# A change to a kernel

A Trainium2 kernel in Tile. Each change is traced through the code before it is run; then its result is given, and at the end why.

## The inputs

From the reference program:

~~~python
kernel_name = 'mk_sandwich_d1_jaxref_r8_cf1b76'
~~~

The reference program's inputs, by name, type and shape:

~~~text
L0_attn_x: float32 [16, 256, 256]
L0_attn_W_Q: float32 [16, 256, 128]
L0_attn_W_K: float32 [16, 256, 128]
L0_attn_W_V: float32 [16, 256, 128]
L0_attn_W_O: float32 [16, 128, 256]
L0_attn_b_Q: float32 [16, 128]
L0_attn_b_K: float32 [16, 128]
L0_attn_b_V: float32 [16, 128]
L0_attn_b_O: float32 [256]
L0_ffn_gate_W_packed: int32 [2048, 128]
L0_ffn_gate_scales: float32 [2048, 8]
L0_ffn_up_W_packed: int32 [2048, 128]
L0_ffn_up_scales: float32 [2048, 8]
L0_ffn_down_W_packed: int32 [256, 1024]
L0_ffn_down_scales: float32 [256, 64]
~~~

## The kernel

This version passes the check below. Parts that the changes do not touch are left out, as marked.

~~~python
import math
from collections import deque
from contextlib import ExitStack
import concourse.bass as bass
import concourse.tile as tile
from concourse import mybir
from concourse._compat import with_exitstack
from concourse.masks import make_identity
# ... lines 9 to 14 stand in the diff
P = 128
NT = B * S
TB = 512
NBLK = NT // TB
NG = 8
BIG = 1.0e30
EPS = 1e-5
@with_exitstack
def kernel_body(
    ctx: ExitStack,
    tc: tile.TileContext,
    x: bass.AP,
    wq: bass.AP,
    wk: bass.AP,
    wv: bass.AP,
    wo: bass.AP,
# ... lines 31 to 41 left out
):
    nc = tc.nc
    qscale = -1.0 / math.sqrt(E)
    const = ctx.enter_context(tc.tile_pool(name="const", bufs=1))
    wp = ctx.enter_context(tc.tile_pool(name="w", bufs=2))
    work = ctx.enter_context(tc.tile_pool(name="work", bufs=2))
    small = ctx.enter_context(tc.tile_pool(name="small", bufs=3))
    dram = ctx.enter_context(tc.tile_pool(name="dram", bufs=1, space=bass.MemoryType.DRAM))
    ps = ctx.enter_context(tc.tile_pool(name="ps", bufs=1, space=bass.MemoryType.PSUM))
    def f(ap):
        return ap.bitcast(F32)
    ident = const.tile([P, P], F32, name="ident")
    make_identity(nc, ident)
# ... lines 55 to 58 left out
        compare_op=ALU.is_ge, fill=BIG, base=0, channel_multiplier=1,
    )
    mhalf = const.tile([P, 4], F32, name="mhalf")
    nc.gpsimd.memset(mhalf, -0.5)
    bqk = const.tile([P, 3, H], F32, name="bqk")
    bqs = const.tile([P, H], F32, name="bqs")
    boT = const.tile([P, 2], F32, name="boT")
    x1d = dram.tile([NT, D], F32, name="x1d")
    XT = {}
    ready = set()
    queue = [None]
    def dma(dst, src):
        if queue[0] is None:
            queue[0] = nc.sync.dma_start(dst, src).ins
            return
# ... lines 74 to 87 stand in the diff
            ins = op(dst, *args, **kw)
        last[ins.ins.engine] = ins.ins
# ... lines 90 to 110 stand in the diff
        return False
    def add(jobs, job):
        jobs.append([job, 0])
    def overdue(time):
# ... lines 115 to 127 stand in the diff
                if jobs is not splits:
                    for e in range(2):
                        credit[e] -= spent[e] - before[e]
    def finish(jobs):
        while jobs:
            step(jobs, True)
            overdue(now[0] + 2)
    def await_(found, key, jobs):
        while key not in found:
            step(jobs, True)
    def half(t, b, hf):
        r = b * TB + hf * S
        return t[r : r + S, :].rearrange("(t p) d -> p t d", p=P)
    def ln_stats(srcs):
        n = len(srcs)
        st = small.tile([P, 4, 6], F32, tag="st", name="st")
        mv = small.tile([P, 4, 2], F32, tag="mv", name="mv")
        rs = small.tile([P, 4], F32, tag="rs", name="rs")
        for t in range(n):
            run(nc.vector.bn_stats, st[:, t, :], srcs[t])
            if t % 2:
                yield
        for t in range(n):
            run(nc.vector.bn_aggr, mv[:, t, :], st[:, t, :])
        run(nc.vector.tensor_scalar, rs[:, :n], mv[:, :n, 1], EPS, None, ALU.add)
        run(nc.gpsimd.tensor_tensor, rs[:, :n], rs[:, :n], mhalf[:, :n], ALU.pow)
        yield
        return mv, rs
    def pairs_of_h(ap, out):
        return ap.rearrange("p (two h) -> p two h" if out else "p (h two) -> p two h", two=2)
    def ln_apply(dst, src, mv, rs, t):
        spent[1] += D
# ... lines 160 to 171 stand in the diff
        return work.tile([P, 4, D], F32, tag="wide", name=name, bufs=4)
    def spread(hop, tr):
        to = hop.rearrange("(k j) a n -> a j k n", k=4)
        for a in range(4):
            dma(to[a], tr[32 * a : 32 * (a + 1)])
    def turn_tokens(hop, xn):
        tr = wide("xtr").rearrange("p a b -> p (a b)").rearrange("p (k m i) -> p k m i", k=4, m=8)
        for kt in range(2):
            run(
                nc.vector.transpose,
                tr[:, :, 4 * kt : 4 * kt + 4, :].rearrange("p k t i -> p t k i"),
                xn[:, :, kt * P : (kt + 1) * P].rearrange("p t (k j) -> p t k j", k=4),
            )
            yield 1 + kt
        spread(hop, tr.rearrange("p k m i -> p k (m i)"))
        yield -3
    def split_tokens(key, hop):
        xr = wide("xr")
        dma(xr, hop)
        yield -5
        xr = xr.rearrange("p a (m i) -> p m a i", m=8)
        xt = work.tile([P, 2, 2, TB], F32R, tag="xT", name="xT", bufs=4)
        for kt in range(2):
            src = xr[:, 4 * kt : 4 * kt + 4]
            hi, lo = (xt[:, h, kt, :].rearrange("p (t a i) -> p t a i", t=4, a=4) for h in range(2))
            run(nc.scalar.copy, hi, src)
            run(nc.gpsimd.tensor_tensor, lo, src, f(hi), ALU.subtract)
            yield
        XT[key] = xt
        ready.add(key)
    def ln1(b):
        xs = [x_load(x, b, hf) for hf in range(2)]
        yield -4
        mv, rs = yield from ln_stats([xs[hf][:, t, :] for hf in range(2) for t in range(2)])
        xn = wide("xn")
        for t in range(4):
            ln_apply(xn[:, t, :], xs[t // 2][:, t % 2, :], mv, rs, t)
            yield
# ... lines 210 to 245 stand in the diff
    def w_raw(g, n):
        src = {"q": wq, "k": wk, "v": wv, "o": wo}[n]
        raw = work.tile([P, 512], F32, tag="raw", name=f"raw{n}", bufs=6)
        dma(raw, src[g])
        RAW[g, n] = raw
    def w_tile(n):
        return wp.tile([P, 2, 1024 if n == "v" else 512], F32R, tag=f"w{n}", name=f"w{n}", bufs=2)
    def w_view(w):
        return w.rearrange("p s (k c) -> p s k c", k=2)
    HALF = {}
    def w_split(p, n):
        raw = RAW.pop((p, n)).rearrange("p (k c) -> p k c", k=2)
        key, done = p, True
        if n == "v":
            key, done = p // 2, p % 2
            w = HALF.pop(key) if done else w_tile(n)
            if not done:
                HALF[key] = w
            wv_ = w_view(w)[:, :, :, (p % 2) * 256 : (p % 2 + 1) * 256]
        else:
            w = w_tile(n)
            wv_ = w_view(w)
        c = qscale if n == "q" else 1.0
        run(nc.scalar.activation, wv_[:, 0], raw, AF.Copy, scale=c)
        if n in "vo":
            run(nc.gpsimd.tensor_tensor, wv_[:, 1], raw, f(wv_[:, 0]), ALU.subtract)
        else:
            run(nc.vector.scalar_tensor_tensor, wv_[:, 1], raw, c, f(wv_[:, 0]), ALU.mult, ALU.subtract)
        ahead = p + (2 if n == "v" else 1)
        if ahead < NG:
            w_raw(ahead, n)
        if done:
            W[key, n] = w_view(w)
            late.append((now[0] + 2, w_keep, (key, n, w)))
# ... lines 280 to 282 left out
    def split(p, n):
        w_split(p, n)
        yield
# ... lines 286 to 301 left out
    MOVING_LAST = ((0, 0), (1, 0), (0, 1))
    STATIONARY_LAST = ((0, 0), (0, 1), (1, 0))
    def mm3(o, terms, passes=STATIONARY_LAST, start=True, stop=True, shared=False):
        todo = [(lhs(a), rhs(c)) for lhs, rhs in terms for a, c in passes]
        for i, (lhs, rhs) in enumerate(todo):
            run(
                nc.tensor.matmul, o, lhs, rhs, start=start and i == 0, stop=stop and i == len(todo) - 1, skip_group_check=shared
            )
    units = [(b, g, j) for b in range(NBLK) for g in range(NG) for j in range(2)]
    N = len(units)
    pairs = [(b, g) for b in range(NBLK) for g in range(NG)]
    Q, K, V, PR, TR, HOP, PT, PH, Z, PO = {}, {}, {}, {}, {}, {}, {}, {}, {}, {}
    def st_qk(i):
        b, g, j = units[i]
        h = 2 * g + j
        await_(ready, (1, b), urgent)
        await_(W, (i // 2, "k"), splits)
        await_(W, (i // 2, "q"), splits)
        xt = XT[1, b]
        wk_, wq_ = W[i // 2, "k"], W[i // 2, "q"]
        cols = slice(j * E, (j + 1) * E)
        pk = ps.tile([P, TB], F32, tag="pk", name="pk")
        mm3(pk, [(lambda a, kt=kt: wk_[:, a, kt, cols], lambda c, kt=kt: xt[:, c, kt, :]) for kt in range(2)], MOVING_LAST)
        kh = work.tile([P, TB], F32R, tag="kh", name="kh")
        kl = work.tile([P, TB], F32R, tag="kl", name="kl")
        kr = work.tile([P, 2, P], F32, tag="kr", name="kr")
        bias = bqk[:, 1, h : h + 1]
        run(nc.scalar.activation, kh, pk, AF.Identity, bias=bias)
        run(nc.scalar.activation, kr, pk.rearrange("p (a c) -> p a c", a=2)[:, :, 0:P], AF.Identity, bias=bias)
        run(nc.vector.scalar_tensor_tensor, kl, pk, bias, f(kh), ALU.add, ALU.subtract)
        K[i] = (kh, kl, kr)
        pq = ps.tile([P, TB], F32, tag="pq", name="pq")
        mm3(pq, [(lambda a, kt=kt: wq_[:, a, kt, cols], lambda c, kt=kt: xt[:, c, kt, :]) for kt in range(2)], MOVING_LAST)
        qh = work.tile([P, 2, P], F32R, tag="qh", name="qh")
        ql = work.tile([P, 2, P], F32R, tag="ql", name="ql")
        qr = work.tile([P, 2, P], F32, tag="qr", name="qr")
# ... lines 338 to 345 stand in the diff
        await_(W, (w, "v"), splits)
        xt, wt = XT[1, w // (NG // 2)], W[w, "v"]
        pv = ps.tile([P, 4 * E], F32, tag="pv", name="pv")
        tok = slice(bi * S + hf * P, bi * S + hf * P + P)
        mm3(pv, [(lambda a, kt=kt: xt[:, a, kt, tok], lambda c, kt=kt: wt[:, c, kt, :]) for kt in range(2)])
        if hf == 0:
            if bi == 0:
                V[w] = [
# ... lines 354 to 363 stand in the diff
        pr = work.tile([P, 3, 2, P], F32, tag="pr", name="pr")
        mn = small.tile([P, 2, 2], F32, tag="mn", name="mn")
        sm = small.tile([P, 2, 2], F32, tag="sm", name="sm")
        rc = small.tile([P, 2, 2], F32, tag="rc", name="rc")
        parts = ((0, slice(0, 1)), (1, slice(1, 3)))
        scb = []
        for bi in range(2):
            sc = ps.tile([P, 3 * P], F32, tag="sc", name="sc", bufs=2)
            ks = slice(bi * S, (bi + 1) * S)
            run(nc.tensor.matmul, sc[:, 0:P], qr[:, bi, :], kr[:, bi, :], start=True, stop=True)
            mm3(sc[:, P:], [(lambda a: (qh, ql)[a][:, bi, :], lambda c: (kh, kl)[c][:, ks])])
            for q, cs in ((0, slice(0, P)), (1, slice(P, 3 * P))):
                run(
                    nc.vector.tensor_tensor_reduce,
                    sc[:, cs], sc[:, cs], mask[:, 2 * P - (cs.stop - cs.start) :], scale=1.0, scalar=3.0e38,
                    op0=ALU.add, op1=ALU.min, accum_out=mn[:, bi, q : q + 1],
                )
# ... lines 381 to 395 stand in the diff
                    ALU.mult, ALU.mult,
                )
        PR[u] = pr
# ... lines 399 to 410 stand in the diff
        spread(HOP[u], TR.pop(u).rearrange("p k m i -> p k (m i)"))
    def st_b(u):
        pt = work.tile([P, 4, 6, 32], F32, tag="pt", name="pt")
        dma(pt.rearrange("p a m i -> p a (m i)"), HOP.pop(u))
        PT[u] = pt
    def st_p(u):
        pt = PT.pop(u).rearrange("p a m i -> p m a i")
        ph = work.tile([P, 2, 2, P], F32R, tag="ph", name="ph")
# ... lines 419 to 427 stand in the diff
        ph, pl, pd = PH.pop(u)
        vh, vl, vr = V[u // 4]
        e = slice(u % 4 * E, (u % 4 + 1) * E)
        pz = ps.tile([P, TB], F32, tag="pz", name="pz")
        for bi in range(2):
            o = pz[:, bi * S : (bi + 1) * S]
            mm3(o, [(lambda a: (vh, vl)[a][:, bi, e], lambda c: (ph, pl)[c][:, :, bi, :])], MOVING_LAST, stop=False)
            run(nc.tensor.matmul, o[:, P:], vr[:, bi, e], pd[:, bi, :], start=False, stop=True)
# ... lines 436 to 443 stand in the diff
        await_(W, (p, "o"), splits)
        w = W[p, "o"]
        z = [Z[2 * p + j] for j in range(2)]
        if g == 0:
            PO[b, dh] = ps.tile([P, TB], F32, tag=f"po{dh}", name="po")
        po = PO[b, dh]
        cols = slice(dh * P, (dh + 1) * P)
        mm3(
            po, [(lambda a, j=j: w[:, a, j, cols], lambda c, j=j: z[j][c]) for j in range(2)], MOVING_LAST,
            start=g == 0, stop=g == NG - 1, shared=True,
        )
# ... lines 455 to 461 stand in the diff
        return wide("oback").rearrange("p a b -> p (a b)").rearrange("p (a h t j) -> p a h t j", a=4, h=2, t=4)
    def back(tr, dh, src):
        return run(
            nc.vector.transpose, tr[:, :, dh].rearrange("p a t j -> p t a j"),
            src.rearrange("p (t a j) -> p t a j", t=4, a=4),
        )
    def back_load(tr):
        hop = dram.tile([P, 4, 2 * P], F32, tag="ohop", name="ohop", bufs=2)
        spread(hop, tr.rearrange("p a h t j -> p a (h t j)"))
        yield -3
        o = wide("o")
        dma(o, hop)
        yield -5
        o = o.rearrange("p k (h t j) -> p t h k j", h=2, t=4)
        return [o[:, t] for t in range(4)]
    def cols4(ap):
        return ap.rearrange("p (h k j) -> p h k j", h=2, k=4)
    HOP2 = {}
    def mid(b, oT):
        tr = back_tile()
        for dh in range(2):
            back(tr, dh, oT[:, dh])
            yield 1 + dh
        o = yield from back_load(tr)
        xs = [x_load(x, b, hf) for hf in range(2)]
        xt = [xs[t // 2][:, t % 2, :] for t in range(4)]
        mv, rs = yield from ln_stats(o)
        att = wide("att")
        for t in range(4):
            ln_apply(cols4(att[:, t, :]), o[t], mv, rs, t)
            yield
        for hf in range(2):
            run(nc.gpsimd.tensor_tensor, xs[hf], xs[hf], att[:, 2 * hf : 2 * hf + 2, :], ALU.add)
            yield
        mv, rs = yield from ln_stats(xt)
        for hf in range(2):
            dma(half(x1d, b, hf), xs[hf])
        xn = wide("xn")
        for t in range(4):
            ln_apply(pairs_of_h(xn[:, t, :], True), pairs_of_h(xt[t], False), mv, rs, t)
            yield
        HOP2[b] = dram.tile([P, 4, 2 * P], F32, name=f"xhop{b}")
        yield from turn_tokens(HOP2[b], xn)
        ready.add((0, b))
# ... lines 506 to 526 stand in the diff
        if then:
# ... lines 528 to 624 stand in the diff
    def end_now(b, oT, tags):
        fa = wide("fa")
        for hf in range(2):
# ... lines 628 to 668 stand in the diff
        odd = i % 2 == 1
        if p >= 0 and not odd and p < len(pairs):
            b, g = pairs[p]
            if g == 0 and b + 1 < NBLK:
                add(urgent, ln1(b + 1))
            if b == 0 and g == 7:
                pieces = [(fg, n) for fg in range(NG) for n in "gud"]
# ... lines 676 to 683 stand in the diff
            st_o(p - 1, i % 2)
        slot()
        if i + 4 < N:
            st_qk(i + 4)
        if 0 <= i + 3 < N:
            st_t(i + 3)
        if 0 <= i < N:
            st_z(i)
        if i + 4 < N:
            st_v(i + 4)
        if 0 <= i + 2 < N:
            st_b(i + 2)
        if 0 <= i + 3 < N:
            st_w(i + 3)
        for pn, n in ((p + 1, "o"), (p + 5, "v")) if odd else ((p + 3, "k"), (p + 3, "q")):
            if pn > {"o": -1, "v": 2}.get(n, 0):
                w_get(pn, n)
# ... lines 701 to 735 stand in the diff
    import numpy as np
    import concourse.bacc as bacc
    from concourse.bass_utils import run_bass_kernel_spmd
    a = {n.removeprefix("L0_"): np.asarray(v) for n, v in inputs.items()}
    def heads(w):
        return w.reshape(NG, 2, 2, P, E).transpose(0, 3, 2, 1, 4).reshape(NG, P, 512)
    def rows(w):
        return w.reshape(NG, P, 2, P).transpose(0, 3, 2, 1).reshape(NG, P, 256)
    def row_scales(s):
        return s.reshape(NG, P, 2, 8).transpose(0, 3, 2, 1).reshape(NG, 8, 256)
    laid = {
        "x": a["attn_x"].reshape(NT, D),
        "wq": heads(a["attn_W_Q"]),
        "wk": heads(a["attn_W_K"]),
        "wv": heads(a["attn_W_V"]),
        "wo": a["attn_W_O"].reshape(NG, 2, E, D).transpose(0, 2, 1, 3).reshape(NG, P, 512),
# ... lines 752 to 763 left out
    arrays, args = {}, []
    for name, v in laid.items():
        v = np.ascontiguousarray(v)
        arrays[f"in_{name}"] = v
        args.append(nc.dram_tensor(f"in_{name}", v.shape, mybir.dt.from_np(v.dtype), kind="ExternalInput").ap())
    for i, (shape, dtype) in enumerate(_OUTS):
# ... lines 770 to 775 left out
~~~

## The check

Each version is built for the chip and then run in the instruction-level simulator with its race detector on. The run must end, and the outputs must be finite and agree with the reference within bounds. A version can fail by a data race, a semaphore race, a deadlock, NaN or inf, wrong values, a read of memory that it has not written, or a refusal by the build. The simulator fills memory that was never written with NaN and refuses most reads of bytes that still belong to an earlier tile. Tile gives a tile its slot at its first write; tiles of one tag take their slots in the order in which the code first writes them, while other ready work may be reordered; a deadlock over slots is found when the kernel is built. The race detector takes semaphore waits and drains, with what follows from them, as order. Queue order serves between TensorE's matmuls and transposes, except in the row-tile case below; on another engine it does not order a compute instruction's write after an earlier compute instruction's read, whatever the distance. It also counts as data races, when nothing orders them, two engines on one PSUM bank and 32-partition quadrant, reads included; two matmuls from different row tiles of one tiling mode into one bank and quadrant; and two Pool instructions in which different Q7 cores both read or both write the same 16 partitions, the cores being counted from each operand's start partition. A wait on an engine's compute instruction covers its earlier compute instructions. Most reads of SBUF or PSUM bytes last written under another tensor's name are refused, padding included.

## Change 1, to the kernel above

~~~diff
--- before.py
+++ after.py
@@ -9,6 +9,7 @@
 F32 = mybir.dt.float32
 F32R = mybir.dt.float32r
 I32 = mybir.dt.int32
+BF16 = mybir.dt.bfloat16
 AF = mybir.ActivationFunctionType
 ALU = mybir.AluOpType
 B, S, D, H, E, FF = 16, 256, 256, 16, 128, 2048
@@ -74,14 +75,13 @@
         with tc.issue_after(queue[0]):
             queue[0] = nc.sync.dma_start(dst, src).ins
     last = {}
-    strict = [False]
     spent = [0, 0]
     def run(op, dst, *args, **kw):
         if op.__self__ in (nc.vector, nc.gpsimd):
             cols = max(math.prod(ap.shape[1:]) for ap in (dst, args[0]))
+            if op == nc.vector.tensor_scalar:
+                cols //= 2
             spent[op.__self__ is nc.gpsimd] += 100 + cols
-        if not strict[0]:
-            return op(dst, *args, **kw)
         with ExitStack() as behind:
             for m in last.values():
                 behind.enter_context(tc.issue_after(m))
@@ -90,21 +90,14 @@
         return ins
     urgent, behind, splits, idle = deque(), deque(), deque(), deque()
     now = [0]
-    marks = {}
     late = deque()
-    def front(ins):
-        marks[ins.ins.engine] = ins.ins
     def step(jobs, force=False):
         while jobs and (force or jobs[0][1] <= now[0]):
-            with ExitStack() as after:
-                if not strict[0]:
-                    for m in marks.values():
-                        after.enter_context(tc.issue_after(m))
-                try:
-                    wait = next(jobs[0][0]) or 1
-                except StopIteration:
-                    jobs.popleft()
-                    continue
+            try:
+                wait = next(jobs[0][0]) or 1
+            except StopIteration:
+                jobs.popleft()
+                continue
             jobs[0][1] = now[0] + abs(wait)
             if wait > 0:
                 return True
@@ -115,13 +108,13 @@
         while late and late[0][0] <= time:
             _, do, args = late.popleft()
             do(*args)
-    share = [480, 480]
+    share = [480, 560]
     credit = [0, 0]
     def slot():
         now[0] += 1
         overdue(now[0])
         for e in range(2):
-            credit[e] = min(credit[e] + share[e], 2 * share[e])
+            credit[e] = min(credit[e] + share[e], 4 * share[e])
         for jobs in (urgent, splits, behind, idle):
             before = list(spent)
             if (jobs is splits or min(credit) > 0) and step(jobs):
@@ -160,12 +153,15 @@
         run(nc.gpsimd.tensor_scalar, dst, src, mv[:, t, 0:1], rs[:, t : t + 1], ALU.subtract, ALU.mult)
     def ln_shift(mv, rs, n):
         nb = small.tile([P, 4], F32, tag="nb", name="nb")
-        nc.vector.scalar_tensor_tensor(nb[:, :n], mv[:, :n, 0], -1.0, rs[:, :n], ALU.mult, ALU.mult)
+        run(nc.vector.scalar_tensor_tensor, nb[:, :n], mv[:, :n, 0], -1.0, rs[:, :n], ALU.mult, ALU.mult)
         return nb
     def ln_apply_act(dst, src, nb, rs, t):
-        nc.scalar.activation(dst, src, AF.Identity, bias=nb[:, t : t + 1], scale=rs[:, t : t + 1])
-    def x_load(src, b, hf):
-        xs = work.tile([P, 2, D], F32, tag="xs", name="xs", bufs=4)
+        run(nc.scalar.activation, dst, src, AF.Identity, bias=nb[:, t : t + 1], scale=rs[:, t : t + 1])
+    def x_load(src, b, hf, tag=None):
+        if tag:
+            xs = work.tile([P, 3, D], F32, tag=tag, name="xs")[:, 0:2]
+        else:
+            xs = work.tile([P, 2, D], F32, tag="xs", name="xs", bufs=4)
         dma(xs, half(src, b, hf))
         return xs
     def wide(name):
@@ -210,36 +206,38 @@
         hop = dram.tile([P, 4, 2 * P], F32, tag="xhop", name="xhop", bufs=2)
         yield from turn_tokens(hop, xn)
         yield from split_tokens((1, b), hop)
-    def to_xT(b, hf, xn, tag):
-        tp = ps.tile([P, 2, S], F32, tag=tag, name="tpx")
-        for kt in range(2):
-            for t in range(2):
-                nc.tensor.transpose(
-                    tp[:, kt, t * P : (t + 1) * P], xn[:, t, kt * P : (kt + 1) * P], ident
-                )
-        if hf == 0:
-            XT[1, b] = work.tile([P, 2, 2, TB], F32R, tag="xT", name="xT", bufs=4)
-        cols = slice(hf * S, (hf + 1) * S)
-        hi, lo = XT[1, b][:, 0, :, cols], XT[1, b][:, 1, :, cols]
-        nc.scalar.copy(hi, tp)
-        return nc.vector.tensor_tensor(lo, tp, f(hi), ALU.subtract)
-    def ln1_now(b):
-        xs = [x_load(x, b, hf) for hf in range(2)]
-        yield
-        mvrs = [None, None]
+    def first_tokens():
+        xs = [x_load(x, 0, hf) for hf in range(2)]
+        yield
+        stats = []
         for hf in range(2):
-            mvrs[hf] = yield from ln_stats([xs[hf][:, t, :] for t in range(2)])
+            stats.append((yield from ln_stats([xs[hf][:, t, :] for t in range(2)])))
+        w_split(0, "k")
         xn = wide("xn")
+        nb = ln_shift(*stats[1], 2)
+        for t in range(2):
+            mv, rs = stats[0]
+            run(
+                nc.vector.tensor_scalar,
+                xn[:, t, :], xs[0][:, t, :], mv[:, t, 0:1], rs[:, t : t + 1], ALU.subtract, ALU.mult,
+            )
+        for t in range(2):
+            ln_apply_act(xn[:, 2 + t, :], xs[1][:, t, :], nb, stats[1][1], t)
+        w_split(0, "q")
+        xt = XT[1, 0] = work.tile([P, 2, 2, TB], F32R, tag="xT", name="xT", bufs=4)
         for hf in range(2):
-            for t in range(2):
-                mv, rs = mvrs[hf]
-                nc.vector.tensor_scalar(
-                    xn[:, 2 * hf + t, :], xs[hf][:, t, :], mv[:, t, 0:1], rs[:, t : t + 1], ALU.subtract, ALU.mult
-                )
-        w_split(0, "k")
-        for hf in range(2):
-            front(to_xT(b, hf, xn[:, 2 * hf : 2 * hf + 2, :], ("pk", "pq")[hf]))
-        ready.add((1, b))
+            tp = ps.tile([P, 2, S], F32, tag=("pk", "pq")[hf], name="tpx")
+            for kt in range(2):
+                for t in range(2):
+                    run(
+                        nc.tensor.transpose,
+                        tp[:, kt, t * P : (t + 1) * P], xn[:, 2 * hf + t, kt * P : (kt + 1) * P], ident,
+                    )
+            cols = slice(hf * S, (hf + 1) * S)
+            hi, lo = xt[:, 0, :, cols], xt[:, 1, :, cols]
+            run(nc.scalar.copy, hi, tp)
+            run(nc.vector.tensor_tensor, lo, tp, f(hi), ALU.subtract)
+        ready.add((1, 0))
     W = {}
     RAW = {}
     WD = {}
@@ -338,8 +336,8 @@
         bias = bqs[:, h : h + 1]
         pq2 = pq.rearrange("p (a c) -> p a c", a=2)
         run(nc.scalar.activation, qh, pq2[:, :, P:], AF.Identity, bias=bias)
-        front(run(nc.scalar.activation, qr, pq2[:, :, 0:P], AF.Identity, bias=bias))
-        front(run(nc.vector.scalar_tensor_tensor, ql, pq2[:, :, P:], bias, f(qh), ALU.add, ALU.subtract))
+        run(nc.scalar.activation, qr, pq2[:, :, 0:P], AF.Identity, bias=bias)
+        run(nc.vector.scalar_tensor_tensor, ql, pq2[:, :, P:], bias, f(qh), ALU.add, ALU.subtract)
         Q[i] = (qh, ql, qr)
     def st_v(k):
         w, (hf, bi) = k // 4, divmod(k % 4, 2)
@@ -354,10 +352,10 @@
                     work.tile([P, 2, 4 * E], t, tag=n, name=n) for t, n in ((F32R, "vh"), (F32R, "vl"), (F32, "vr"))
                 ]
             vh, vl, _ = V[w]
-            front(run(nc.scalar.copy, vh[:, bi], pv))
-            front(run(nc.vector.tensor_tensor, vl[:, bi], pv, f(vh[:, bi]), ALU.subtract))
+            run(nc.scalar.copy, vh[:, bi], pv)
+            run(nc.vector.tensor_tensor, vl[:, bi], pv, f(vh[:, bi]), ALU.subtract)
         else:
-            front(run(nc.scalar.copy, V[w][2][:, bi], pv))
+            run(nc.scalar.copy, V[w][2][:, bi], pv)
     def st_s(u):
         qh, ql, qr = Q.pop(u)
         kh, kl, kr = K.pop(u)
@@ -381,15 +379,13 @@
             scb.append(sc.rearrange("p (a c) -> p a c", a=3))
         for bi in range(2):
             for q, cs in parts:
-                front(
-                    run(
+                run(
                         nc.scalar.activation, pr[:, cs, bi, :], scb[bi][:, cs, :], AF.Exp,
                         bias=mn[:, bi, q : q + 1], scale=-1.0, accum_out=sm[:, bi, q : q + 1],
                     )
-                )
         slot()
         for bi in range(2):
-            front(run(nc.vector.reciprocal, rc[:, bi, :], sm[:, bi, :]))
+            run(nc.vector.reciprocal, rc[:, bi, :], sm[:, bi, :])
             for q, cs in parts:
                 run(
                     nc.gpsimd.tensor_scalar, pr[:, cs, bi, :], pr[:, cs, bi, :], rc[:, bi, q : q + 1], 1.0,
@@ -399,12 +395,10 @@
     def st_t(u):
         pr = PR.pop(u)
         tr = work.tile([P, 4, 6, 32], F32, tag="tr", name="tr")
-        front(
-            run(
+        run(
                 nc.vector.transpose,
                 tr.rearrange("p k m i -> p m k i"), pr.rearrange("p c b (k j) -> p (c b) k j", k=4)
             )
-        )
         TR[u] = tr
     def st_w(u):
         HOP[u] = dram.tile([P, 4, 6 * 32], F32, tag="hop", name="hop", bufs=4)
@@ -419,9 +413,9 @@
         pl = work.tile([P, 2, 2, P], F32R, tag="pl", name="pl")
         pd = work.tile([P, 2, P], F32, tag="pd", name="pd")
         four = [t.rearrange("p c b (a i) -> p (c b) a i", a=4) for t in (ph, pl)]
-        front(run(nc.scalar.copy, four[0], pt[:, 0:4]))
+        run(nc.scalar.copy, four[0], pt[:, 0:4])
         run(nc.gpsimd.tensor_tensor, four[1], pt[:, 0:4], f(four[0]), ALU.subtract)
-        front(run(nc.scalar.copy, pd.rearrange("p b (a i) -> p b a i", a=4), pt[:, 4:6]))
+        run(nc.scalar.copy, pd.rearrange("p b (a i) -> p b a i", a=4), pt[:, 4:6])
         PH[u] = (ph, pl, pd)
     def st_z(u):
         b, g, j = units[u]
@@ -436,8 +430,8 @@
         zh = work.tile([P, TB], F32R, tag="zh", name="zh", bufs=3)
         zl = work.tile([P, TB], F32R, tag="zl", name="zl", bufs=3)
         bias = bqk[:, 2, 2 * g + j : 2 * g + j + 1]
-        front(run(nc.scalar.activation, zh, pz, AF.Identity, bias=bias))
-        front(run(nc.vector.scalar_tensor_tensor, zl, pz, bias, f(zh), ALU.add, ALU.subtract))
+        run(nc.scalar.activation, zh, pz, AF.Identity, bias=bias)
+        run(nc.vector.scalar_tensor_tensor, zl, pz, bias, f(zh), ALU.add, ALU.subtract)
         Z[u] = (zh, zl)
     def st_o(p, dh):
         b, g = pairs[p]
@@ -455,7 +449,7 @@
         if g == NG - 1:
             if dh == 0:
                 PO[b] = wide("oT").rearrange("p a b -> p (a b)").rearrange("p (h n) -> p h n", h=2)
-            front(run(nc.scalar.activation, PO[b][:, dh], po, AF.Identity, bias=boT[:, dh : dh + 1]))
+            run(nc.scalar.activation, PO[b][:, dh], po, AF.Identity, bias=boT[:, dh : dh + 1])
             if dh == 1:
                 add(behind, mid(b, PO.pop(b)))
     def back_tile():
@@ -506,21 +500,20 @@
     FW = {}
     FD = {}
     FSRC = {"g": (gp, gs), "u": (up, us), "d": (dp, ds)}
-    def f_tile(n):
-        return wp.tile([P, 2, 2, 256], F32R, tag=f"f{n}", name=f"w{n}", bufs=2)
     LD = {}
-    def f_temp(dtype, name):
-        return work.tile([P, 2, 256], dtype, tag="raw", name=name, bufs=6)
     def f_load(g, n):
         psrc, ssrc = FSRC[n]
-        ld = f_temp(F32, "ld")
+        ld = work.tile([P, 2, 256], F32, tag="raw", name="ld", bufs=6)
         pk, sc = ld[:, 0, :].bitcast(I32), ld[:, 1, :]
         dma(pk, psrc[g])
         dma(sc, ssrc[g].unsqueeze(1).to_broadcast([8, 16, 256]))
         LD[g, n] = pk, sc
     def f_make(g, n, then):
         pk, sc = LD.pop((g, n))
-        c, sg, t, v = f_temp(I32, "codes"), f_temp(F32, "sg"), f_temp(F32, "t"), f_temp(F32, "v")
+        def small_tile(dtype, name):
+            return work.tile([P, 2, 256], dtype, tag="code", name=name, bufs=3)
+        c = work.tile([P, 2, 256], I32, tag="raw", name="codes", bufs=6)
+        sg, t, v = small_tile(BF16, "sg"), small_tile(BF16, "t"), small_tile(BF16, "v")
         run(nc.vector.tensor_scalar, c[:, 0, :], pk, 15, None, ALU.bitwise_and)
         run(nc.vector.tensor_scalar, c[:, 1, :], pk, 4, 15, ALU.arith_shift_right, ALU.bitwise_and)
         yield
@@ -528,97 +521,216 @@
             f_load(*then)
         run(nc.vector.tensor_scalar, sg, c, 8.0, -2.0, ALU.is_ge, ALU.mult)
         run(nc.vector.tensor_scalar, c, c, 7, None, ALU.bitwise_and)
-        yield
-        run(nc.vector.tensor_scalar, t, c, 4.0, 0.5, ALU.max, ALU.mult)
-        run(nc.vector.scalar_tensor_tensor, v, c, 0.5, t, ALU.mult, ALU.add)
-        yield
-        run(nc.vector.tensor_scalar, t, c, 6.0, 8.0, ALU.max, ALU.subtract)
-        run(nc.gpsimd.tensor_tensor, v, v, t, ALU.add)
+        run(nc.vector.tensor_scalar, t, c, 2.0, 8.0, ALU.mult, ALU.subtract)
+        yield
+        run(nc.vector.scalar_tensor_tensor, v, c, 0.5, t, ALU.mult, ALU.max)
+        run(nc.vector.scalar_tensor_tensor, v, c, 2.0, v, ALU.subtract, ALU.max)
         yield
         run(nc.vector.scalar_tensor_tensor, v, sg, 1.0, v, ALU.add, ALU.mult)
-        run(nc.gpsimd.tensor_tensor, v, v, sc.unsqueeze(1).to_broadcast([P, 2, 256]), ALU.mult)
-        yield
-        w = f_tile(n) if strict[0] else w_view(w_tile("kqo"["gud".index(n)]))
-        run(nc.scalar.copy, w[:, 0], v)
-        run(nc.gpsimd.tensor_tensor, w[:, 1], v, f(w[:, 0]), ALU.subtract)
+        scb = sc.unsqueeze(1).to_broadcast([P, 2, 256])
+        if n == "d":
+            full = work.tile([P, 2, 256], F32, tag="raw", name="full", bufs=6)
+            w = f_tile(n)
+            run(nc.gpsimd.tensor_tensor, full, v, scb, ALU.mult)
+            yield
+            run(nc.scalar.copy, w[:, 0], full)
+            run(nc.gpsimd.tensor_tensor, w[:, 1], full, f(w[:, 0]), ALU.subtract)
+        else:
+            full = work.tile([P, 8, P], F32, tag="eight", name="full", bufs=1)
+            run(nc.gpsimd.tensor_tensor, full[:, 0:4].rearrange("p (k c) n -> p k (c n)", k=2), v, scb, ALU.mult)
+            yield
+            a11, a21, a12, a22, s1, s2, s3, s4 = (full[:, m] for m in range(8))
+            for o, l, r, op in (
+                (s1, a21, a22, ALU.add), (s2, s1, a11, ALU.subtract), (s3, a11, a21, ALU.subtract),
+                (s4, a12, s2, ALU.subtract),
+            ):
+                run(nc.gpsimd.tensor_tensor, o, l, r, op)
+            yield
+            w = f_tile("u")
+            run(nc.scalar.copy, w[:, 0], full)
+            run(nc.gpsimd.tensor_tensor, w[:, 1, 0:4], full[:, 0:4], f(w[:, 0, 0:4]), ALU.subtract)
+            yield
+            run(nc.gpsimd.tensor_tensor, w[:, 1, 4:8], full[:, 4:8], f(w[:, 0, 4:8]), ALU.subtract)
         late.append((now[0] + 2, f_keep, (g, n, w)))
         yield
+    def f_tile(n):
+        if n == "d":
+            return wp.tile([P, 2, 2, 256], F32R, tag="fd", name="wd", bufs=2)
+        if n == "g":
+            return wp.tile([P, 2, 1024], F32R, tag="wv", name="wg", bufs=2).rearrange("p s (m c) -> p s m c", m=8)
+        return wp.tile([P, 2, 8, P], F32R, tag="fs", name="wu", bufs=2)
     def f_keep(g, n, w):
-        FD[g, n] = dram.tile([P, 2, 2, 256], F32, name=f"f{n}{g}")
+        FD[g, n] = dram.tile(list(w.shape), F32, name=f"f{n}{g}")
         dma(FD[g, n], f(w))
-    def f_get(sb, g, n):
-        if sb < NBLK // 2:
+    def f_get(k, n):
+        sb, g = divmod(k, NG)
+        if sb < NSB:
             while (g, n) not in FD:
                 step(idle, True)
                 overdue(now[0] + 2)
             w = f_tile(n)
             dma(f(w), FD[g, n])
-            FW[sb, g, n] = w
+            FW[k, n] = w
+    NSB = NBLK // 2
+    NGRP = NSB * NG
+    X = {}
     I = {}
-    def st_gu(q, c):
-        sb, g, bb = parts[q]
-        b = 2 * sb + bb
-        await_(ready, (2, b), urgent)
-        for n in "gu":
-            await_(FW, (sb, g, n), idle)
-        xt = XT[2, b]
-        wg, wu = FW[sb, g, "g"], FW[sb, g, "u"]
-        cols = slice(c * P, (c + 1) * P)
-        pg = ps.tile([P, TB], F32, tag=("pk", "pq")[c], name="pg")
-        mm3(pg, [(lambda a, kt=kt: wg[:, a, kt, cols], lambda s, kt=kt: xt[:, s, kt, :]) for kt in range(2)], MOVING_LAST)
-        pu = ps.tile([P, TB], F32, tag="sc", name="pu", bufs=2)
-        mm3(pu, [(lambda a, kt=kt: wu[:, a, kt, cols], lambda s, kt=kt: xt[:, s, kt, :]) for kt in range(2)], MOVING_LAST)
-        ge = work.tile([P, TB], F32, tag="kh", name="ge")
-        nc.scalar.activation(ge, pg, AF.Gelu_apprx_tanh)
-        it = work.tile([P, TB], F32, tag="kl", name="it")
-        nc.vector.tensor_tensor(it, pu, ge, ALU.mult)
-        th, tl, bufs = (("zh", "zl", 3), ("ph", "pl", 2))[c]
-        ih = work.tile([P, TB], F32R, tag=th, name="ih", bufs=bufs)
-        il = work.tile([P, TB], F32R, tag=tl, name="il", bufs=bufs)
-        front(nc.scalar.copy(ih, it))
-        front(nc.vector.tensor_tensor(il, it, f(ih), ALU.subtract))
-        I[q, c] = (ih, il)
+    def x_ops(sb):
+        xr = []
+        for b in (2 * sb, 2 * sb + 1):
+            xr.append(wide("xr"))
+            dma(xr[-1], HOP2[b])
+            yield -1
+        yield -5
+        def block(kt, bb):
+            return xr[bb].rearrange("p a (m i) -> p m a i", m=8)[:, 4 * kt : 4 * kt + 4]
+        def four(ap):
+            return ap.rearrange("p (t a i) -> p t a i", t=4, a=4)
+        ops = X[sb] = {}
+        def put(name, hi, lo, src):
+            run(nc.scalar.copy, four(hi), src)
+            run(nc.gpsimd.tensor_tensor, four(lo), src, f(four(hi)), ALU.subtract)
+            ops[name] = hi, lo
+        def pair():
+            t = work.tile([P, 2, 2, TB], F32R, tag="xT", name="xT", bufs=4)
+            return [(t[:, 0, k], t[:, 1, k]) for k in range(2)]
+        def less(o, a, b):
+            run(nc.gpsimd.tensor_tensor, o, a, b, ALU.subtract)
+        x11, x12, x21, x22 = block(0, 0), block(0, 1), block(1, 0), block(1, 1)
+        p1, p2 = pair()
+        put("11", *p1, x11)
+        yield
+        put("21", *p2, x21)
+        yield
+        t1, t3, t4 = x11, x12, x21
+        less(t1, x12, x11)
+        yield
+        less(t3, x22, x12)
+        yield
+        t2 = four(sb_tile("raw", "xsum", 6))
+        less(t2, x22, t1)
+        yield
+        p1, p2 = pair()
+        put("t2", *p1, t2)
+        yield
+        less(t4, t2, x21)
+        yield
+        put("t1", *p2, t1)
+        yield
+        w = w_tile("k")
+        put("t3", w[:, 0], w[:, 1], t3)
+        yield
+        w = w_tile("q")
+        put("22", w[:, 0], w[:, 1], x22)
+        yield
+        hi = work.tile([P, TB], F32R, tag="ph", name="xh")
+        lo = work.tile([P, TB], F32R, tag="pl", name="xl")
+        put("t4", hi, lo, t4)
+        yield
+    def sb_tile(tag, name, bufs):
+        return work.tile([P, TB], F32, tag=tag, name=name, bufs=bufs)
+    class Two:
+        def __init__(self, k, n):
+            self.k, self.n = k, n
+            self.w = FW[k, n]
+            self.tag = "pk" if n == "g" else "pq"
+        def product(self, bank, slot_, op, start):
+            sb = self.k // NG
+            while sb not in X or op not in X[sb]:
+                step(idle if idle and sb else behind, True)
+                overdue(now[0] + 2)
+            hl = X[sb][op]
+            mm3(bank, [(lambda a: self.w[:, a, slot_], lambda c: hl[c])], MOVING_LAST, start=start, shared=True)
+        def copy(self, bank, tag, bufs=2):
+            t = sb_tile(tag, "part", bufs)
+            run(nc.scalar.copy, t, bank)
+            return t
+        def done(self, c, bb, a, op, b, engine=None):
+            t = sb_tile("raw", "sum", 6)
+            run((engine or nc.vector).tensor_tensor, t, a, b, op)
+            if self.n == "g":
+                run(nc.scalar.activation, t, t, AF.Gelu_apprx_tanh)
+                GE[self.k, c, bb] = t
+            else:
+                run(nc.vector.tensor_tensor, t, t, GE.pop((self.k, c, bb)), ALU.mult)
+                tag, pool = (("vh", work), ("vl", work), ("vr", work), ("wo", wp))[2 * bb + c]
+                i = pool.tile([P, 2, TB], F32R, tag=tag, name="inter", bufs=2)
+                run(nc.scalar.copy, i[:, 0], t)
+                run(nc.vector.tensor_tensor, i[:, 1], t, f(i[:, 0]), ALU.subtract)
+                I[self.k, c, bb] = i
+        def m1(self):
+            self.a = ps.tile([P, TB], F32, tag=self.tag, name="pa")
+            self.product(self.a, 0, "11", True)
+            self.m1_ = self.copy(self.a, "kh")
+        def m2(self):
+            d = ps.tile([P, TB], F32, tag="sc", name="pd2", bufs=2)
+            self.product(d, 2, "21", True)
+            self.done(0, 0, d, ALU.add, self.m1_)
+        def m6(self):
+            self.product(self.a, 5, "t2", False)
+            self.u2 = self.copy(self.a, "kl")
+        def m5(self):
+            self.f = ps.tile([P, TB], F32, tag="sc", name="pf", bufs=2)
+            self.product(self.f, 4, "t1", True)
+            self.m5_ = self.copy(self.f, "zh", 3)
+        def m7(self):
+            self.product(self.a, 6, "t3", False)
+            self.u3 = self.copy(self.a, "zl", 3)
+            self.done(1, 1, self.u3, ALU.add, self.m5_, nc.gpsimd)
+        def m3(self):
+            self.product(self.f, 7, "22", False)
+            self.done(0, 1, self.f, ALU.add, self.u2)
+        def m4(self):
+            e = ps.tile([P, TB], F32, tag=self.tag, name="pe")
+            self.product(e, 3, "t4", True)
+            self.done(1, 0, self.u3, ALU.subtract, e)
+    GE = {}
+    GRP = {}
+    def part(k, name):
+        if k < NGRP:
+            for n in "gu":
+                if (k, n) not in GRP:
+                    GRP[k, n] = Two(k, n)
+                getattr(GRP[k, n], name)()
     ACC = {}
     X1 = {}
-    def st_d(q, halves, cs=(0, 1)):
-        sb, g, bb = parts[q]
+    def st_d(k, bb, dh):
+        if not 0 <= k < NGRP:
+            return
+        sb, g = divmod(k, NG)
         b = 2 * sb + bb
-        await_(FW, (sb, g, "d"), idle)
-        w = FW[sb, g, "d"]
+        w = FW[k, "d"]
         tags = (("po0", "po1"), ("pv", "pz"))[bb]
-        for dh in halves:
-            if g == 0 and 0 in cs:
-                ACC[b, dh] = ps.tile([P, TB], F32, tag=tags[dh], name="pd")
-            po = ACC[b, dh]
-            cols = slice(dh * P, (dh + 1) * P)
-            mm3(
-                po, [(lambda a, k=k: w[:, a, k, cols], lambda s, k=k: I[q, k][s]) for k in cs], MOVING_LAST,
-                start=g == 0 and 0 in cs, stop=g == NG - 1 and 1 in cs, shared=True,
-            )
-            if g == NG - 1 and 1 in cs:
-                if sb < NBLK // 2 - 1:
-                    if dh == 0:
-                        ACC[b] = back_tile()
-                    front(back(ACC[b], dh, po))
-                    if dh == 1:
-                        add(urgent, end(b, ACC.pop(b)))
-                else:
-                    if dh == 0:
-                        ACC[b] = wide("oT").rearrange("p a b -> p (a b)").rearrange("p (h n) -> p h n", h=2)
-                    front(nc.scalar.copy(ACC[b][:, dh], po))
-                    if dh == 1:
-                        add(urgent, end_now(b, ACC.pop(b), tags))
+        if g == 0:
+            ACC[b, dh] = ps.tile([P, TB], F32, tag=tags[dh], name="pd")
+        po = ACC[b, dh]
+        cols = slice(dh * P, (dh + 1) * P)
+        mm3(
+            po, [(lambda a, c=c: w[:, a, c, cols], lambda s, c=c: I[k, c, bb][:, s]) for c in range(2)], MOVING_LAST,
+            start=g == 0, stop=g == NG - 1, shared=True,
+        )
+        if g == NG - 1:
+            if sb < NSB - 1:
+                if dh == 0:
+                    ACC[b] = back_tile()
+                back(ACC[b], dh, po)
+                if dh == 1:
+                    add((urgent, behind)[bb], end(b, ACC.pop(b)))
+            else:
+                if dh == 0:
+                    ACC[b] = wide("oT").rearrange("p a b -> p (a b)").rearrange("p (h n) -> p h n", h=2)
+                run(nc.scalar.copy, ACC[b][:, dh], po)
+                if dh == 1:
+                    add(urgent, end_now(b, ACC.pop(b), tags))
     def end(b, tr):
         o = yield from back_load(tr)
         mv, rs = yield from ln_stats(o)
         nb = ln_shift(mv, rs, 4)
         yield
-        fa = wide("fa")
         for t in range(4):
-            ln_apply_act(cols4(fa[:, t, :]), o[t], nb, rs, t)
-            yield
-        for hf in range(2):
-            nc.gpsimd.tensor_tensor(X1[b][hf], X1[b][hf], fa[:, 2 * hf : 2 * hf + 2, :], ALU.add)
+            run(nc.scalar.activation, o[t], o[t], AF.Identity, bias=nb[:, t : t + 1], scale=rs[:, t : t + 1])
+            to = cols4(X1[b][t // 2][:, t % 2, :])
+            run(nc.gpsimd.tensor_tensor, to, to, o[t], ALU.add)
             yield
         for hf in range(2):
             dma(half(out, b, hf), X1[b][hf])
@@ -628,41 +740,35 @@
             tp = ps.tile([P, 2, D], F32, tag=tags[hf], name="tpo")
             for t in range(2):
                 for dh in range(2):
-                    nc.tensor.transpose(
-                        tp[:, t, dh * P : (dh + 1) * P], oT[:, dh, (2 * hf + t) * P : (2 * hf + t + 1) * P], ident
+                    run(
+                        nc.tensor.transpose,
+                        tp[:, t, dh * P : (dh + 1) * P], oT[:, dh, (2 * hf + t) * P : (2 * hf + t + 1) * P], ident,
                     )
             mv, rs = yield from ln_stats([tp[:, t, :] for t in range(2)])
             nb = ln_shift(mv, rs, 2)
             for t in range(2):
                 ln_apply_act(fa[:, 2 * hf + t, :], tp[:, t, :], nb, rs, t)
-            (nc.vector if b == NBLK - 1 else nc.gpsimd).tensor_tensor(
-                X1[b][hf], X1[b][hf], fa[:, 2 * hf : 2 * hf + 2, :], ALU.add
-            )
+            run(nc.vector.tensor_tensor, X1[b][hf], X1[b][hf], fa[:, 2 * hf : 2 * hf + 2, :], ALU.add)
             dma(half(out, b, hf), X1[b][hf])
             yield
-    def scale_bias():
-        nc.gpsimd.tensor_scalar(bqs, bqk[:, 0, :], qscale, 1.0, ALU.mult, ALU.mult)
-        yield
-    first = ln1_now(0)
+    first = first_tokens()
     next(first)
-    for n in "kqvo":
+    for n in "kqv":
         w_raw(0, n)
     dma(bqk[:, 0, :], bq)
     dma(bqk[:, 1, :], bk)
     dma(bqk[:, 2, :], bv)
     dma(boT, bo)
     w_raw(1, "v")
+    w_raw(0, "o")
     warm = ps.tile([P, 4, P], F32, tag="pz", name="warm")
     for n in range(24):
-        nc.tensor.transpose(warm[:, n % 4, :], ident, ident)
+        run(nc.tensor.transpose, warm[:, n % 4, :], ident, ident)
     add(urgent, first)
     finish(urgent)
-    add(urgent, scale_bias())
-    for p, n in ((0, "q"), (0, "v"), (1, "v")):
-        add(splits, split(p, n))
-    finish(urgent)
-    finish(splits)
-    strict[0] = True
+    run(nc.gpsimd.tensor_scalar, bqs, bqk[:, 0, :], qscale, 1.0, ALU.mult, ALU.mult)
+    for p in range(2):
+        w_split(p, "v")
     w_get(2, "v")
     for i in range(-4, N + 2):
         p = i // 2
@@ -676,8 +782,8 @@
                 f_load(*pieces[0])
                 for m, piece in enumerate(pieces):
                     add(idle, f_make(*piece, pieces[m + 1] if m + 1 < len(pieces) else None))
-            if b == NBLK - 1 and 4 <= g < 6:
-                add(urgent, split_tokens((2, g - 4), HOP2[g - 4]))
+            if b == NBLK - 1 and g == 2:
+                add(behind, x_ops(0))
         if 0 <= i + 3 < N:
             st_s(i + 3)
         if 0 <= p - 1 < len(pairs):
@@ -701,35 +807,42 @@
         if 0 <= i + 1 < N:
             st_p(i + 1)
         slot()
-        if i == N - 4:
+        if i == N - 5:
             for n in "gud":
-                f_get(0, 0, n)
-    parts = [(sb, g, bb) for sb in range(NBLK // 2) for g in range(NG) for bb in range(2)]
-    strict[0], share[:] = False, (4000, 4000)
-    for q in range(len(parts) + 1):
-        stages = []
-        if q < len(parts):
-            sb, g, bb = parts[q]
-            if g == 3 and sb + 1 < NBLK // 2:
-                b = 2 * sb + 2 + bb
-                await_(ready, (0, b), behind)
-                add(urgent, split_tokens((2, b), HOP2[b]))
-            if g == NG - 2:
-                b = 2 * sb + bb
-                X1[b] = [x_load(x1d, b, hf) for hf in range(2)]
-            stages.extend((st_gu, (q, c)) for c in range(2))
-        if 0 < q < len(parts):
-            stages.extend((st_d, (q - 1, (hf,))) for hf in range(2))
-            stages = [stages[n] for n in (0, 2, 1, 3)]
-        elif q > 0:
-            stages.extend((st_d, (q - 1, (0, 1), (c,))) for c in range(2))
-        for st, args in stages:
-            st(*args)
-            for _ in range(2 if q < 2 or q >= len(parts) - 2 else 1):
-                slot()
-        if q < len(parts) and bb == 0:
+                f_get(0, n)
+        if i >= N - 3:
+            for name in (("m1",), ("m2",), ("m6",), (), ())[i - (N - 3)]:
+                part(0, name)
+    share[:] = 500, 800
+    for k in range(NGRP + 1):
+        sb, g = divmod(k, NG)
+        if k < NGRP:
+            if g == 3 and sb + 1 < NSB:
+                while not {(0, 2 * sb + 2), (0, 2 * sb + 3)} <= ready:
+                    step(behind, True)
+                add(idle, x_ops(sb + 1))
+            if g == NG - 1:
+                for b in (2 * sb, 2 * sb + 1):
+                    X1[b] = [x_load(x1d, b, hf, ("pr", "tr")[b % 2]) for hf in range(2)]
+        if k > 0:
+            for name in ("m1", "m2", "m6"):
+                part(k, name)
+        st_d(k - 1, 1, 0)
+        slot()
+        part(k, "m5")
+        slot()
+        part(k, "m7")
+        st_d(k - 1, 1, 1)
+        slot()
+        part(k, "m3")
+        st_d(k - 1, 0, 0)
+        slot()
+        part(k, "m4")
+        st_d(k - 1, 0, 1)
+        if k < NGRP:
             for n in "gud":
-                f_get(*((sb, g + 1) if g + 1 < NG else (sb + 1, 0)), n)
+                f_get(k + 1, n)
+        slot()
     finish(urgent)
 _OUTS = [((NT, D), "float32")]
 def kernel(**inputs):
~~~

### Trace

1. The diff, in order.
- `BF16` is added. `strict` and `marks`/`front` go, so `run` always chains per engine. `share` and the credit cap grow.
- LN helpers go through `run`. `x_load` may take tag `pr` or `tr`. `ln1_now`/`to_xT` become `first_tokens`, using `pk` and `pq`.
- FP4 decode uses bf16 tiles, tag `code`. New tags are `eight` and `fs`; `fg` and `fu` go, and gate weights load into `wv`.
- Gate/up become seven products (`Two`, `x_ops`) in banks `pk`, `pq`, `sc`. Results `I` sit in `vh`, `vl`, `vr`, `wo`; temporaries sit in `raw`, `kh`, `kl`, `zh`, `zl`.
- `st_d`, `end`, `end_now`, the prologue and the final loop are rewritten.

2. Decode. Is `v` the FP4 value? `t` = 2c-8, then max(0.5c, t), then max(c-2, v). For c = 0..7 this gives 0, .5, 1, 1.5, 2, 3, 4, 6. `sg` is -2 for codes of 8 and up, taken before `c` is masked with 7, and (sg+1)*v applies the sign. All of these are exact in bf16, and the scale multiply writes F32 `full`.

3. Product algebra. `full[:, 0:4]` as `p (k c) n` gives m = 2k+c, so `a11, a21, a12, a22` is the right order for the transposed weight. s1=a21+a22, s2=s1-a11, s3=a11-a21, s4=a12-s2; t1=x12-x11, t3=x22-x12, t2=x22-t1, t4=t2-x21. This is Winograd's form.
Slots used: m1 0·11, m2 2·21, m6 5·t2, m5 4·t1, m7 6·t3, m3 7·22, m4 3·t4. C11=m1+m2, C12=(m5+m3)+u2, C22=u3+m5, C21=u3-m4. `done(c, bb, ...)` indices are (0,0), (0,1), (1,1), (1,0), which match.

4. In-place x blocks. Is an operand lost? x11 is split by `put("11", ...)` before t1 overwrites it. x12 is overwritten after t1 has used it. x21 is split before t4 replaces it. x22 is never overwritten and is split near the end. Nothing is lost.

5. PSUM accumulation. `m6` has start=False on the bank `m1` started. The page on PSUM says a matmul without first_mm adds where the bit is set, and allows a synchronised read in the middle of a group. The `copy` read is ordered by Tile, and `shared=True` skips the group check. `self.f` is started by m5 and continued by m3 in its own `sc` bank, so no foreign start clears its bits.

6. PSUM slots. At i=125 `m1` takes `pk`/`pq`, last used by `st_qk(127)` at i=123. `m2` at i=126 takes both `sc`, last used by `st_s(127)` at i=124. m5 takes both after m2's readers. m4's `pe` waits for `self.a`, whose last reader is m7's copy, earlier in the code. The next group's m1 waits for `pe`'s reader, also earlier. Down projections use `po0`, `po1`, `pv`, `pz`, idle after attention. VectorE takes one PSUM input in m2, m3 and m4; the GpSimd add in m7 takes `u3` and `m5_`, both SBUF.

7. `I` slots. `vh` has 2: I[k-1,0,0] and I[k,0,0]. I[k-2,0,0] was read by `st_d(k-2, 0, ·)` in iteration k-1, before m2 of k. On the first trip, I[0,0,0] is written at i=126, when V[31] is live and V[30] ended with unit 123. `wo` is written in m7 at k=0, after the attention loop.

8. Weights. `f_get(0, n)` at i=123 follows `st_v(127)` in that iteration, so `wv`'s readers precede it. `fd` holds k and k+1; FW[k-1,"d"] is read before the prefetch at the end of iteration k. FW[k,"u"] is last read by m4 of k, before `f_get(k+1, n)`. The rotations hold.

9. `x_ops(0)` keeps one `wk`, `wq`, `ph` and `pl` slot. Can attention deadlock with one left? `st_p(i+1)` follows `st_z(i)`, so one `ph` suffices. For `wk`, `w_get(p+3)` at i=2p would wait for `st_qk(2p+5)`, emitted in the next iteration behind it. Before that, PE runs only `st_s` and `st_o`, whose inputs come from DMAs and ACT work issued earlier, so PE reaches the matmuls and frees the slot. It is a stall. The body of `w_get` is not printed.

10. `x_ops(sb+1)` takes the second slots and the other two `xT`. `x_ops(2)`, added at k=11, reuses those of sb=0, last read at k=7.

11. `raw`, 6 slots. In the prologue k, q, v, v1, o make five; `w_split(0, "k")` issues the sixth, and the seventh waits for raw k, already read in the code. In the last phase live ones are GE, a sum and `xsum`. Fits.

12. X1 in `pr`/`tr`, 2 slots each: the load at k=15 waits for the `out` DMA of `end(0)` and `end(1)`, which must come earlier on the sync queue. They are added at k=8 and need about 18 slots each; k=8..14 has 35, and `behind` comes before `idle`. The generators' DMA delays overlap. The order should hold. `finish(urgent)` ends the run; only `end_now` is then pending, as `end(5)` starts at k=24.

13. `wide`, 4 slots: `x_ops` holds two; `end` needs tr then o. If `x_ops` is late, `product` forces the remaining puts before m3, ahead of `st_d(k-1, 0, 0)`, and the puts need no `wide`. The last superblock uses two oT and two fa.

14. Space, in bytes. Work: 151552 + `code` 3072 + `eight` 4096 = 158720. `wp`: 40960 + `fd` 8192 + `fs` 16384 = 65536. Const (mask read as 1 KiB; its line is left out) and small add about 2720: 226976 in all, under 229376 (224 KiB). The 208 KiB usable figure is exceeded, but the passing version's own 219808 already exceeds it, so that carveout does not bind here as stated. About 2.4 KB remains; the risk is the exact limit.

15. Prologue. `bqs` is written by GpSimd before the loop's first `st_qk`. W[0,"k"] and W[0,"q"] come from `first_tokens`, W[0,"v"] from the two direct `w_split` calls. `xn` has all four rows written before the transposes.

16. Weighing: no fault follows from the printed lines. The riskiest access is the accumulation of m6 and m7 on a bank already read, closed by `start=False` on a bank of its own; after it come the SBUF total and the `pr`/`tr` reload at k=15. The forecast is a pass.

Verdict before the run: it passes the check (chance of passing: 73 in 100).

### Result

The version passed the check.

## Why change 1 passed

A near version deadlocked:

~~~text
DeadlockException: Deadlock detected!
Tile fa_16264 (needed by I-16265, InstActivation from kernel.py::88) is waiting for a slot of tag 'wide' of pool 'work' (bufs=4); all of that tag's slots are held by fa_16248, o_15947, o_15987, xr_16250.
Tile pe_16319 (needed by I-16320, InstMatmult from kernel.py::88) is waiting for a slot of tag 'pk' of pool 'ps' (bufs=1); all of that tag's slots are held by pa_16201.
If the tiles on a line above must be live at the same time, raise bufs= for their tag or give some of them another tag.
  line 887, in kernel: with tile.TileContext(nc) as tc:
~~~

From that version to this one:

~~~diff
--- before.py
+++ after.py
@@ -728,10 +728,8 @@
         nb = ln_shift(mv, rs, 4)
         yield
-        fa = wide("fa")
         for t in range(4):
-            ln_apply_act(cols4(fa[:, t, :]), o[t], nb, rs, t)
-            yield
-        for hf in range(2):
-            run(nc.gpsimd.tensor_tensor, X1[b][hf], X1[b][hf], fa[:, 2 * hf : 2 * hf + 2, :], ALU.add)
+            run(nc.scalar.activation, o[t], o[t], AF.Identity, bias=nb[:, t : t + 1], scale=rs[:, t : t + 1])
+            to = cols4(X1[b][t // 2][:, t % 2, :])
+            run(nc.gpsimd.tensor_tensor, to, to, o[t], ALU.add)
             yield
         for hf in range(2):
~~~

The tightest place is tag `wide`, four slots. In the main phase two `end` jobs, one in `urgent` and one in `behind`, can each hold an `o` while `x_ops` wants two `xr`. That is exactly four.

The line that keeps it right is in-place normalisation: `run(nc.scalar.activation, o[t], o[t], AF.Identity, ...)`, followed by `run(nc.gpsimd.tensor_tensor, to, to, o[t], ALU.add)` straight into `X1[b]`. No `end` job asks for another `wide` slot once `o` is loaded.

The near version added `fa = wide("fa")` to each `end`. Its message shows `fa_16264` waiting while `fa_16248`, `o_15947`, `o_15987` and `xr_16250` fill the tag. The waiting instruction is an InstActivation. `run` chains each engine's instructions with `tc.issue_after(m)`, so later ACT work stands behind it. That likely includes the other job's remaining `fa` activations, the splits that read `xr_16250`, and the `copy` that would release `pa_16201`, for which `pe_16319` waits. The message names holders, not those readers.

The deciding rule, from the message and code, is that a slot must not wait for readers queued behind the waiting instruction.

The trace in hindsight. The forecast was right, but step 13, which covers the decisive tag, only partly explains it. It counts "x_ops holds two; end needs tr then o" for one job. The near version's message shows two `o` tiles live, so two jobs plus two `xr` make four.

Step 13 is also false in "forces the remaining puts before m3, ahead of `st_d(k-1, 0, 0)`": `m3` needs "22", and the "t4" put comes after it, forced only by `m4`, which follows that `st_d`.

Step 9 is incomplete where it says the inputs of `st_s` and `st_o` come from DMAs and ACT work: `kl`, `ql` and `zl` are written by `nc.vector.scalar_tensor_tensor`. Those too are issued earlier, so its conclusion stands.

Step 9 rested on the unprinted `w_get`, step 14 on the unseen mask line. The pass settles the space total, the slot rotations and the `pr`/`tr` reload for the build and simulator. On the chip: not run.

To carry over. When generator jobs share a slot tag and every engine's instructions are chained in code order, count the tiles all concurrently live jobs hold, and check that no waiting write stands ahead of the reads that free a slot.
